# Second tile's partner rows loaded one shift group at a time, with semaphores of their own and per-group waits before the pair products

A Trainium2 kernel in raw Bass, reviewed for correctness before it was run.

## The reference

~~~python
import numpy as np
import jax
import jax.numpy as jnp
def _softmax(x, axis=-1):
    return jax.nn.softmax(x, axis=axis)
def _gelu(x):
    return jax.nn.gelu(x, approximate=True)
def _silu(x):
    return jax.nn.silu(x)
def _sigmoid(x):
    return jax.nn.sigmoid(x)
def _layernorm(x, axis=-1, eps=1e-05):
    m = jnp.mean(x, axis=axis, keepdims=True)
    v = jnp.var(x, axis=axis, keepdims=True)
    return (x - m) / jnp.sqrt(v + eps)
def _scatter_add(tgt, idx, src, axis=0):
    return tgt.at[idx].add(src)
def _segment_sum(src, seg, n):
    return jax.ops.segment_sum(src, seg, n)
kernel_name = 'mk_dlrm_tower_d1_rec_r8_eb191a'
def setup_inputs(seed: int=0):
    np.random.seed(seed)
    _w = jnp.asarray
    def _rec_inputs():
        import jax
        import jax.numpy as jnp
        _tk = jax.random.key(seed)
        dense_ctx = jax.random.normal(jax.random.fold_in(_tk, 190), (1024, 16), jnp.float32)
        ids = jnp.stack([jax.random.randint(jax.random.fold_in(_tk, 200 + f), (1024,), 0, v, jnp.int32) for f, v in enumerate([12500, 12500, 125000, 12500, 1000, 1250, 1250, 12500, 1250, 12500, 125000, 125000, 12500, 1000, 125000, 125000, 125000, 1000, 125000, 1250, 1250, 12500, 1000, 1000, 1000, 1000, 12500, 125000, 1250, 125000, 1000, 1250, 1000, 12500, 12500, 12500, 1250, 1250, 125000])], axis=1)
        tbl_0 = 0.05 * jax.random.normal(jax.random.fold_in(_tk, 500 + 0), (12500, 16), jnp.float32)
        tbl_1 = 0.05 * jax.random.normal(jax.random.fold_in(_tk, 500 + 1), (12500, 16), jnp.float32)
        tbl_2 = 0.05 * jax.random.normal(jax.random.fold_in(_tk, 500 + 2), (125000, 16), jnp.float32)
        tbl_3 = 0.05 * jax.random.normal(jax.random.fold_in(_tk, 500 + 3), (12500, 16), jnp.float32)
        tbl_4 = 0.05 * jax.random.normal(jax.random.fold_in(_tk, 500 + 4), (1000, 16), jnp.float32)
        tbl_5 = 0.05 * jax.random.normal(jax.random.fold_in(_tk, 500 + 5), (1250, 16), jnp.float32)
        tbl_6 = 0.05 * jax.random.normal(jax.random.fold_in(_tk, 500 + 6), (1250, 16), jnp.float32)
        tbl_7 = 0.05 * jax.random.normal(jax.random.fold_in(_tk, 500 + 7), (12500, 16), jnp.float32)
        tbl_8 = 0.05 * jax.random.normal(jax.random.fold_in(_tk, 500 + 8), (1250, 16), jnp.float32)
        tbl_9 = 0.05 * jax.random.normal(jax.random.fold_in(_tk, 500 + 9), (12500, 16), jnp.float32)
        tbl_10 = 0.05 * jax.random.normal(jax.random.fold_in(_tk, 500 + 10), (125000, 16), jnp.float32)
        tbl_11 = 0.05 * jax.random.normal(jax.random.fold_in(_tk, 500 + 11), (125000, 16), jnp.float32)
        tbl_12 = 0.05 * jax.random.normal(jax.random.fold_in(_tk, 500 + 12), (12500, 16), jnp.float32)
        tbl_13 = 0.05 * jax.random.normal(jax.random.fold_in(_tk, 500 + 13), (1000, 16), jnp.float32)
        tbl_14 = 0.05 * jax.random.normal(jax.random.fold_in(_tk, 500 + 14), (125000, 16), jnp.float32)
        tbl_15 = 0.05 * jax.random.normal(jax.random.fold_in(_tk, 500 + 15), (125000, 16), jnp.float32)
        tbl_16 = 0.05 * jax.random.normal(jax.random.fold_in(_tk, 500 + 16), (125000, 16), jnp.float32)
        tbl_17 = 0.05 * jax.random.normal(jax.random.fold_in(_tk, 500 + 17), (1000, 16), jnp.float32)
        tbl_18 = 0.05 * jax.random.normal(jax.random.fold_in(_tk, 500 + 18), (125000, 16), jnp.float32)
        tbl_19 = 0.05 * jax.random.normal(jax.random.fold_in(_tk, 500 + 19), (1250, 16), jnp.float32)
        tbl_20 = 0.05 * jax.random.normal(jax.random.fold_in(_tk, 500 + 20), (1250, 16), jnp.float32)
        tbl_21 = 0.05 * jax.random.normal(jax.random.fold_in(_tk, 500 + 21), (12500, 16), jnp.float32)
        tbl_22 = 0.05 * jax.random.normal(jax.random.fold_in(_tk, 500 + 22), (1000, 16), jnp.float32)
        tbl_23 = 0.05 * jax.random.normal(jax.random.fold_in(_tk, 500 + 23), (1000, 16), jnp.float32)
        tbl_24 = 0.05 * jax.random.normal(jax.random.fold_in(_tk, 500 + 24), (1000, 16), jnp.float32)
        tbl_25 = 0.05 * jax.random.normal(jax.random.fold_in(_tk, 500 + 25), (1000, 16), jnp.float32)
        tbl_26 = 0.05 * jax.random.normal(jax.random.fold_in(_tk, 500 + 26), (12500, 16), jnp.float32)
        tbl_27 = 0.05 * jax.random.normal(jax.random.fold_in(_tk, 500 + 27), (125000, 16), jnp.float32)
        tbl_28 = 0.05 * jax.random.normal(jax.random.fold_in(_tk, 500 + 28), (1250, 16), jnp.float32)
        tbl_29 = 0.05 * jax.random.normal(jax.random.fold_in(_tk, 500 + 29), (125000, 16), jnp.float32)
        tbl_30 = 0.05 * jax.random.normal(jax.random.fold_in(_tk, 500 + 30), (1000, 16), jnp.float32)
        tbl_31 = 0.05 * jax.random.normal(jax.random.fold_in(_tk, 500 + 31), (1250, 16), jnp.float32)
        tbl_32 = 0.05 * jax.random.normal(jax.random.fold_in(_tk, 500 + 32), (1000, 16), jnp.float32)
        tbl_33 = 0.05 * jax.random.normal(jax.random.fold_in(_tk, 500 + 33), (12500, 16), jnp.float32)
        tbl_34 = 0.05 * jax.random.normal(jax.random.fold_in(_tk, 500 + 34), (12500, 16), jnp.float32)
        tbl_35 = 0.05 * jax.random.normal(jax.random.fold_in(_tk, 500 + 35), (12500, 16), jnp.float32)
        tbl_36 = 0.05 * jax.random.normal(jax.random.fold_in(_tk, 500 + 36), (1250, 16), jnp.float32)
        tbl_37 = 0.05 * jax.random.normal(jax.random.fold_in(_tk, 500 + 37), (1250, 16), jnp.float32)
        tbl_38 = 0.05 * jax.random.normal(jax.random.fold_in(_tk, 500 + 38), (125000, 16), jnp.float32)
        _rk = jax.random.fold_in(_tk, 7)
        W_top1 = 0.05 * jax.random.normal(jax.random.fold_in(_tk, 801), (400, 512), jnp.float32)
        W_top2 = 0.0441942 * jax.random.normal(jax.random.fold_in(_tk, 802), (512, 256), jnp.float32)
        W_top3 = 0.0625 * jax.random.normal(jax.random.fold_in(_tk, 803), (256, 1), jnp.float32)
        b_top1 = jnp.zeros((512,), jnp.float32)
        b_top2 = jnp.zeros((256,), jnp.float32)
        return (dense_ctx, ids, tbl_0, tbl_1, tbl_2, tbl_3, tbl_4, tbl_5, tbl_6, tbl_7, tbl_8, tbl_9, tbl_10, tbl_11, tbl_12, tbl_13, tbl_14, tbl_15, tbl_16, tbl_17, tbl_18, tbl_19, tbl_20, tbl_21, tbl_22, tbl_23, tbl_24, tbl_25, tbl_26, tbl_27, tbl_28, tbl_29, tbl_30, tbl_31, tbl_32, tbl_33, tbl_34, tbl_35, tbl_36, tbl_37, tbl_38, W_top1, b_top1, W_top2, b_top2, W_top3)
    dense_ctx, ids, tbl_0, tbl_1, tbl_2, tbl_3, tbl_4, tbl_5, tbl_6, tbl_7, tbl_8, tbl_9, tbl_10, tbl_11, tbl_12, tbl_13, tbl_14, tbl_15, tbl_16, tbl_17, tbl_18, tbl_19, tbl_20, tbl_21, tbl_22, tbl_23, tbl_24, tbl_25, tbl_26, tbl_27, tbl_28, tbl_29, tbl_30, tbl_31, tbl_32, tbl_33, tbl_34, tbl_35, tbl_36, tbl_37, tbl_38, W_top1, b_top1, W_top2, b_top2, W_top3 = _rec_inputs()
    def _L0_rec_setup():
        import jax, jax.numpy as jnp
        import numpy as np
        B, F0, D = (256, 39, 16)
        CROSS = [128, 128, 128]
        key = jax.random.key(seed)
        k0, k1, k2, k3 = jax.random.split(key, 4)
        inputs = jax.random.normal(k0, (B, F0, D), dtype=jnp.float32)
        f0 = jax.random.normal(k1, (F0 * F0, CROSS[0]), dtype=jnp.float32) * 0.05
        f1 = jax.random.normal(k2, (CROSS[0] * F0, CROSS[1]), dtype=jnp.float32) * 0.05
        f2 = jax.random.normal(k3, (CROSS[1] * F0, CROSS[2]), dtype=jnp.float32) * 0.05
        return {'inputs': inputs, 'f0': f0, 'f1': f1, 'f2': f2}
    _L0_rec_all = _L0_rec_setup()
    _L0_rec_in = {k: v for k, v in _L0_rec_all.items() if k in ('f0', 'f1', 'f2')}
    del _L0_rec_all
    return {'dense_ctx': dense_ctx, 'ids': ids, 'tbl_0': tbl_0, 'tbl_1': tbl_1, 'tbl_2': tbl_2, 'tbl_3': tbl_3, 'tbl_4': tbl_4, 'tbl_5': tbl_5, 'tbl_6': tbl_6, 'tbl_7': tbl_7, 'tbl_8': tbl_8, 'tbl_9': tbl_9, 'tbl_10': tbl_10, 'tbl_11': tbl_11, 'tbl_12': tbl_12, 'tbl_13': tbl_13, 'tbl_14': tbl_14, 'tbl_15': tbl_15, 'tbl_16': tbl_16, 'tbl_17': tbl_17, 'tbl_18': tbl_18, 'tbl_19': tbl_19, 'tbl_20': tbl_20, 'tbl_21': tbl_21, 'tbl_22': tbl_22, 'tbl_23': tbl_23, 'tbl_24': tbl_24, 'tbl_25': tbl_25, 'tbl_26': tbl_26, 'tbl_27': tbl_27, 'tbl_28': tbl_28, 'tbl_29': tbl_29, 'tbl_30': tbl_30, 'tbl_31': tbl_31, 'tbl_32': tbl_32, 'tbl_33': tbl_33, 'tbl_34': tbl_34, 'tbl_35': tbl_35, 'tbl_36': tbl_36, 'tbl_37': tbl_37, 'tbl_38': tbl_38, 'W_top1': W_top1, 'b_top1': b_top1, 'W_top2': W_top2, 'b_top2': b_top2, 'W_top3': W_top3, 'L0_rec_f0': _L0_rec_in['f0'], 'L0_rec_f1': _L0_rec_in['f1'], 'L0_rec_f2': _L0_rec_in['f2']}
def reference(dense_ctx, ids, tbl_0, tbl_1, tbl_2, tbl_3, tbl_4, tbl_5, tbl_6, tbl_7, tbl_8, tbl_9, tbl_10, tbl_11, tbl_12, tbl_13, tbl_14, tbl_15, tbl_16, tbl_17, tbl_18, tbl_19, tbl_20, tbl_21, tbl_22, tbl_23, tbl_24, tbl_25, tbl_26, tbl_27, tbl_28, tbl_29, tbl_30, tbl_31, tbl_32, tbl_33, tbl_34, tbl_35, tbl_36, tbl_37, tbl_38, W_top1, b_top1, W_top2, b_top2, W_top3, L0_rec_f0, L0_rec_f1, L0_rec_f2):
    import jax
    import jax.numpy as jnp
    def _L0_rec_ref(inputs, f0, f1, f2):
        import jax, jax.numpy as jnp
        import numpy as np
        B, F0, D = (256, 39, 16)
        CROSS = [128, 128, 128]
        filters = [f0, f1, f2]
        x0 = inputs
        xk = inputs
        outs = []
        for W in filters:
            b, f, d = x0.shape
            g = xk.shape[1]
            z = jnp.einsum('bfd,bgd->bfgd', x0, xk).reshape(b, f * g, d)
            cur = jnp.einsum('bpd,pm->bmd', z, W)
            outs.append(cur)
            xk = cur
        result = jnp.concatenate(outs, axis=1)
        return jnp.sum(result, axis=-1)
    e = jnp.stack([tbl_0[ids[:, 0]], tbl_1[ids[:, 1]], tbl_2[ids[:, 2]], tbl_3[ids[:, 3]], tbl_4[ids[:, 4]], tbl_5[ids[:, 5]], tbl_6[ids[:, 6]], tbl_7[ids[:, 7]], tbl_8[ids[:, 8]], tbl_9[ids[:, 9]], tbl_10[ids[:, 10]], tbl_11[ids[:, 11]], tbl_12[ids[:, 12]], tbl_13[ids[:, 13]], tbl_14[ids[:, 14]], tbl_15[ids[:, 15]], tbl_16[ids[:, 16]], tbl_17[ids[:, 17]], tbl_18[ids[:, 18]], tbl_19[ids[:, 19]], tbl_20[ids[:, 20]], tbl_21[ids[:, 21]], tbl_22[ids[:, 22]], tbl_23[ids[:, 23]], tbl_24[ids[:, 24]], tbl_25[ids[:, 25]], tbl_26[ids[:, 26]], tbl_27[ids[:, 27]], tbl_28[ids[:, 28]], tbl_29[ids[:, 29]], tbl_30[ids[:, 30]], tbl_31[ids[:, 31]], tbl_32[ids[:, 32]], tbl_33[ids[:, 33]], tbl_34[ids[:, 34]], tbl_35[ids[:, 35]], tbl_36[ids[:, 36]], tbl_37[ids[:, 37]], tbl_38[ids[:, 38]]], axis=1)
    z = _L0_rec_ref(e, L0_rec_f0, L0_rec_f1, L0_rec_f2)
    z = z.reshape(z.shape[0], -1)
    h = jnp.concatenate([z, dense_ctx], axis=1)
    h = jnp.maximum(h @ W_top1 + b_top1, 0.0)
    h = jnp.maximum(h @ W_top2 + b_top2, 0.0)
    y = h @ W_top3
    return y
_drawn_inputs = setup_inputs
def setup_inputs(seed=0):
    import zlib
    import numpy as np
    out = dict(_drawn_inputs(seed))
    spreads = {'b_top1': (0.0, 0.566), 'b_top2': (0.0, 0.1)}
    factors = {'tbl_0': 4.454,
     'tbl_1': 4.719,
     'tbl_2': 4.728,
     'tbl_3': 5.007,
     'tbl_4': 4.876,
     'tbl_5': 4.884,
     'tbl_6': 4.847,
     'tbl_7': 4.815,
     'tbl_8': 4.935,
     'tbl_9': 4.569,
     'tbl_10': 5.1,
     'tbl_11': 4.552,
     'tbl_12': 4.261,
     'tbl_13': 4.464,
     'tbl_14': 4.4,
     'tbl_15': 4.824,
     'tbl_16': 5.047,
     'tbl_17': 4.797,
     'tbl_18': 5.097,
     'tbl_19': 4.865,
     'tbl_20': 4.922,
     'tbl_21': 4.914,
     'tbl_22': 4.447,
     'tbl_23': 4.604,
     'tbl_24': 4.557,
     'tbl_25': 4.516,
     'tbl_26': 4.786,
     'tbl_27': 5.022,
     'tbl_28': 4.66,
     'tbl_29': 4.95,
     'tbl_30': 4.858,
     'tbl_31': 4.302,
     'tbl_32': 4.796,
     'tbl_33': 4.766,
     'tbl_34': 4.292,
     'tbl_35': 4.626,
     'tbl_36': 4.879,
     'tbl_37': 4.841,
     'tbl_38': 4.907,
     'L0_rec_f1': 5.15,
     'L0_rec_f2': 8.0}
    for name, (base, spread) in spreads.items():
        noise = np.random.default_rng([zlib.crc32(name.encode()), seed]).standard_normal(out[name].shape)
        drawn = base * np.exp(spread * noise) if base else spread * noise
        out[name] = jnp.asarray(drawn.astype(out[name].dtype))
    for name, factor in factors.items():
        out[name] = (out[name] * factor).astype(out[name].dtype)
    return out
~~~

## The kernel before

This version passed the check below.

Parts that the change does not touch are left out, as marked.

~~~python
import concourse.bass as bass
from concourse import mybir
from contextlib import ExitStack
FP32 = mybir.dt.float32
F32R = mybir.dt.float32r
I32 = mybir.dt.int32
ALU = mybir.AluOpType
ACT = mybir.ActivationFunctionType
AX = mybir.AxisListType
B, F, D, H = 1024, 39, 16, 128
N1, N2, ND = 512, 256, 16
P = 128
BLK_B = P // D
TILE_B = 4 * BLK_B
QUADS = B // P
TILES, BLOCKS = 4, 16
COLS = 4 * P
REP = 3
FX = F + 1
SPARE = P - REP * F
PAIRK = 7
FULL = PAIRK - 1
WHOLE_SHIFTS = REP * FULL
END_FIELDS, END_SHIFTS = 10, 4
END = END_FIELDS * END_SHIFTS
LAST_ROWS = REP * END
X_AT = 320
X_LOADS, END_LOADS, WIDE_STORES, DIAG_LOADS = REP + 1, REP, 2, BLK_B
PARTNER_LOADS, LATE_LOADS = REP + 1, REP + 1 + REP
PIECES = 10
A_PIECES = [0, 2, 4, 6, 8]
D_PIECES = [1, 3, 5, 7, 9]
D_OPS = sum(min(4, F - 4 * q) for q in D_PIECES)
PARTS = 4 * len(A_PIECES)
WARM_UP = 14
TREE = 3
BANKS = 4
class Steps:
    def __init__(self, begin, lag):
        self.pair = [begin + 4 * k for k in range(PAIRK)]
        self.high = [x + 1 for x in self.pair]
        self.low = [x + 2 for x in self.pair]
        self.sum = [x + lag for x in self.pair]
        self.x_bank = begin - 2
        self.x_end = self.pair[FULL - 1] + 2
        self.cur1 = self.sum[-1] + 1
LATE = PAIRK // 2
S_USUAL, S_BEGIN = Steps(3, 7), Steps(8, 5)
S_X = 17
G_LAG = 4
G_STEP = {10 * n + 42: (0, n) for n in range(2, BLOCKS - G_LAG)}
# ... lines 52 to 59 left out
S_Y = 159
Q_HALVE, Q_FINISH, Q_HIGH, Q_LOW = 7, 8, 9, 7
S_X_HIGH, S_X_LOW = 20, 28
LAST_HALVE, LAST_FINISH = [1, 7], [2, 8]
CURS = 3
FIELDS = 4
GATHERS = (F + FIELDS - 1) // FIELDS
WIDE = F + 20
def rows_of(k):
    return P if k < FULL else LAST_ROWS
def g_made(u, at):
    late = [s for s, (back, _) in G_STEP.items() if s < at and (back == 0 or u > 0)]
    return max(0, u * BLOCKS - G_LAG) + len(late)
def x_turned(u, at):
    return min(QUADS * TILES, u * TILES + 1 + len([i for i in range(TILES) if 4 * PIECES * i + S_X <= at]))
def cin_kernel(nc, t, out):
    ctx = ExitStack()
    with ctx:
        def sb(name, shape, dt=FP32):
            return ctx.enter_context(nc.sbuf_tensor(name, shape, dt))
        def bank(name):
            return ctx.enter_context(nc.psum_tensor(name, [P, 512], FP32))
        def sem(name):
            return ctx.enter_context(nc.semaphore(name))
        ident = sb("ident", [P, P])
        w0_hi = sb("w0_hi", [P, PAIRK, H], F32R)
        w0_lo = sb("w0_lo", [P, PAIRK, H], F32R)
        take_low = sb("take_low", [P, 2])
        w1_hi = sb("w1_hi", [P, F * H], F32R)
# ... lines 89 to 101 left out
        x_rep = [sb(f"x_rep{i}", [P, COLS]) for i in range(2)]
        x_stack = sb("x_stack", [REP * F, 2 * P])
        x_end = [sb(f"x_end{i}", [LAST_ROWS, COLS]) for i in range(2)]
        partners = [sb(f"partners{i}", [P, PAIRK, COLS]) for i in range(2)]
        pairs_hi = [sb(f"pairs_hi{i}", [P, COLS], F32R) for i in range(2)]
        pairs_lo = [sb(f"pairs_lo{i}", [P, COLS], F32R) for i in range(2)]
# ... lines 108 to 116 left out
        G = sb("G", [P, TILES, FX, TILE_B])
# ... lines 118 to 126 left out
        gx_bank = bank("gx_bank")
        x_turns = [gx_bank[:, X_AT:X_AT + REP * F], gx_bank[:, X_AT + REP * F:X_AT + 4 * F]]
        h_sums = [cur1_bank[:, m * P:(m + 1) * P] for m in range(N1 // P)]
        h1_last = [pieces[m][:, 0:P] for m in range(N1 // P)]
        h2_last = [pairs[:, 0:P], gx_bank[:, 0:P]]
        w0_raw = partners[1][:, 0:2, :].rearrange("p j c -> p (j c)")[:, 0:PAIRK * H].rearrange(
            "p (k m) -> p k m", m=H)
        w0_swapped = partners[1][:, 2:4, :].rearrange("p j c -> p (j c)")[:, 0:PAIRK * H].rearrange(
            "p (k m) -> p k m", m=H)
        w1_raw = [(parts[i][:, 0:n, :], slice(i * PARTS * H, (i * PARTS + n) * H))
                  for i, n in ((0, PARTS), (1, F - PARTS))]
        shift_rows = G[:].rearrange("p t f b -> p (t f b)")[:, 0:PAIRK * P].rearrange("p (k r) -> p k r", r=P)
        first_banks = pieces + [x_bank, pairs, gx_bank]
        first_pairs = partners[0]
        spare_rows = x_diag[1][:].rearrange("p n e b f -> p (n e b f)")
        first_hi = [pairs_hi[0][:], pairs_hi[1][:], cur1_hi[1][:], spare_rows[:, 0:COLS]]
        first_lo = [pairs_lo[0][:], pairs_lo[1][:], cur1_lo[1][:], spare_rows[:, COLS:2 * COLS]]
        x_wide = t["x_wide"]
        const_loaded = sem("const_loaded")
        w0_loaded = sem("w0_loaded")
        w1_loaded = [sem(f"w1_loaded{i}") for i in range(2)]
        top_loaded = sem("top_loaded")
        ids_loaded = sem("ids_loaded")
        first_row_loaded = sem("first_row_loaded")
        w0_summed = sem("w0_summed")
        w0_hi_ready = sem("w0_hi_ready")
        w0_lo_ready = sem("w0_lo_ready")
        w1_hi_ready = sem("w1_hi_ready")
        w1_lo_ready = sem("w1_lo_ready")
        gathered = [sem(f"gathered{i}") for i in range(2)]
        rows_ready = sem("rows_ready")
        ones_set = sem("ones_set")
        x_rep_loaded = [sem(f"x_rep_loaded{i}") for i in range(2)]
        x_stack_loaded = sem("x_stack_loaded")
        x_end_loaded = [sem(f"x_end_loaded{i}") for i in range(2)]
        transposed = sem("transposed")
        x_cols_ready = sem("x_cols_ready")
        x_bank_ready = sem("x_bank_ready")
        first_partners = sem("first_partners")
        rows_stored = sem("rows_stored")
        wide_stored = sem("wide_stored")
        partners_loaded = [sem(f"partners_loaded{i}") for i in range(2)]
        partners_late = [sem(f"partners_late{i}") for i in range(2)]
        pairs_ready = sem("pairs_ready")
        pairs_hi_ready = sem("pairs_hi_ready")
        pairs_lo_ready = sem("pairs_lo_ready")
        pairs_used = sem("pairs_used")
        cur1_hi_ready = sem("cur1_hi_ready")
        cur1_lo_ready = sem("cur1_lo_ready")
        sum1_ready = sem("sum1_ready")
        l2d_ready = sem("l2d_ready")
        l2a_ready = sem("l2a_ready")
        acc_done = sem("acc_done")
        prod_done = sem("prod_done")
        tree_done = sem("tree_done")
        halved = sem("halved")
        cur2_ready = sem("cur2_ready")
        cur2_hi_ready = sem("cur2_hi_ready")
        cur2_lo_ready = sem("cur2_lo_ready")
        x_hi_ready = sem("x_hi_ready")
        x_lo_ready = sem("x_lo_ready")
        diag_cleared = sem("diag_cleared")
        x_diag_loaded = [sem(f"x_diag_loaded{i}") for i in range(2)]
        g_ready = sem("g_ready")
        g_copied = sem("g_copied")
        l3_ready = sem("l3_ready")
        l3_copied = sem("l3_copied")
        h1_ready = sem("h1_ready")
        h1_copied = sem("h1_copied")
        h2_ready = sem("h2_ready")
        h2_copied = sem("h2_copied")
        last_added = sem("last_added")
        sum2_last = sem("sum2_last")
        h1_last_ready = sem("h1_last_ready")
        h1_last_act = sem("h1_last_act")
        h1_last_dve = sem("h1_last_dve")
        h2_last_ready = sem("h2_last_ready")
        h2_last_act = sem("h2_last_act")
        h2_last_dve = sem("h2_last_dve")
        y_ready = sem("y_ready")
        y_copied = sem("y_copied")
        out_stored = sem("out_stored")
        block = ctx.enter_context(nc.Block())
# ... lines 210 to 220 left out
        def _(sp):
# ... lines 222 to 238 left out
                sp.dma_start(some, src[TILE_B:P, 0, :]).then_inc(wide_stored, 16)
                more = bass.AP(flat.tensor, flat.offset + (F + FIELDS) * COLS, [[D, P], [FIELDS * COLS, 4], [1, D]])
                sp.dma_start(more, src[:, 1:5, :]).then_inc(wide_stored, 16)
            def load_x(tile, i):
                wait(sp, pairs_ready, (tile - 1) * PAIRK)
                wait(sp, x_cols_ready, tile - 1)
                sp.wait_ge(rows_stored, (tile + 1) * 16)
                first = x_wide[bass.ds(tile, 1), 0:F, :].rearrange("o r c -> (o r) c")
                for r in range(REP):
                    sp.dma_start(x_rep[i % 2][r * F:(r + 1) * F, :], first).then_inc(x_rep_loaded[i % 2], 16)
                sp.dma_start(x_rep[i % 2][REP * F:P, :], first[0:SPARE, :]).then_inc(x_rep_loaded[i % 2], 16)
            def load_stack(tile):
                wait(sp, transposed, tile)
                first = x_wide[bass.ds(tile, 1), 0:F, :].rearrange("o r c -> (o r) c")
                for r in range(REP):
                    sp.dma_start(x_stack[r * F:(r + 1) * F, 0:P], first[:, r * P:(r + 1) * P]
                                 ).then_inc(x_stack_loaded, 16)
                sp.dma_start(x_stack[0:F, P:2 * P], first[:, REP * P:4 * P]).then_inc(x_stack_loaded, 16)
            def load_end(tile, i):
                first = x_wide[bass.ds(tile, 1), 0:F, :].rearrange("o r c -> (o r) c")
                end = first[SPARE:SPARE + 1, :]
                src = bass.AP(end.tensor, end.offset, [[0, END_SHIFTS], [COLS, END_FIELDS], [1, COLS]])
                for r in range(REP):
                    sp.dma_start(x_end[i % 2][r * END:(r + 1) * END, :], src).then_inc(x_end_loaded[i % 2], 16)
            def load_partners(tile, i, a, b, loaded):
                if tile == 2 and a == 0:
                    sp.wait_ge(pairs_lo_ready, PAIRK)
                sp.wait_ge(wide_stored, (tile + 1) * WIDE_STORES * 16)
                flat = x_wide[bass.ds(tile, 1), :, :]
                for r in range(REP):
                    src = bass.AP(flat.tensor, flat.offset + (r + a * REP) * COLS,
                                  [[COLS, F], [REP * COLS, b - a], [1, COLS]])
                    sp.dma_start(partners[i % 2][r * F:(r + 1) * F, a:b, :], src).then_inc(loaded[i % 2], 16)
                src = bass.AP(flat.tensor, flat.offset + (WHOLE_SHIFTS + a) * COLS,
                              [[COLS, SPARE], [COLS, b - a], [1, COLS]])
                sp.dma_start(partners[i % 2][REP * F:P, a:b, :], src).then_inc(loaded[i % 2], 16)
            def load_late(tile, i):
                load_end(tile, i)
                load_partners(tile, i, LATE, FULL, partners_late)
                flat = x_wide[bass.ds(tile, 1), :, :]
                src = bass.AP(flat.tensor, flat.offset + (SPARE + WHOLE_SHIFTS) * COLS,
                              [[COLS, END_SHIFTS], [COLS, END_FIELDS], [1, COLS]])
                for r in range(REP):
                    sp.dma_start(partners[i % 2][r * END:(r + 1) * END, FULL, :], src
                                 ).then_inc(partners_late[i % 2], 16)
            def load_diag(tile, i, half):
                split, used = value(sp, tile + 1), value(sp, (tile - 1) * 4 + 2 * half + 2)
                sp.wait_ge(x_lo_ready, split)
                if isinstance(tile, int) and tile == 0:
                    sp.wait_ge(diag_cleared, half + 1)
                else:
                    sp.wait_ge(g_ready, used)
                for b in range(BLK_B):
                    at = slice(b * D, (b + 1) * D)
                    sp.dma_start(x_diag[half][at, :, :, b, :].bitcast(FP32), x_split[i % 2][at, 2 * half:2 * half + 2].bitcast(FP32)
                                 ).then_inc(x_diag_loaded[half], 16)
            store_tile(0, 0)
            load_x(0, 0)
            load_stack(0)
            load_end(0, 0)
            sp.wait_ge(wide_stored, WIDE_STORES * 16)
            store_tile(1, 1)
            load_x(1, 1)
            sp.wait_ge(w0_lo_ready, 1)
            sp.wait_ge(cur1_hi_ready, 1)
            load_partners(1, 1, 0, LATE, partners_loaded)
            load_late(1, 1)
            load_stack(1)
            def quad(u, first, last):
                for i in range(TILES):
                    tile, ahead = u * TILES + i, not (last and i >= TILES - 2)
                    if ahead:
                        store_tile(tile + 2, (i + 2) % TILES)
                    load_diag(tile, i, 0)
                    if ahead:
                        load_x(tile + 2, (i + 2) % TILES)
                        load_partners(tile + 2, (i + 2) % TILES, 0, LATE, partners_loaded)
                        load_late(tile + 2, (i + 2) % TILES)
                    if ahead:
                        load_stack(tile + 2)
                    load_diag(tile, i, 1)
                    if first and i == 0:
                        load_top()
            def load_top():
                sp.dma_start(w2[:], t["w2"].rearrange("(f g) m -> g f m", g=H)).then_inc(top_loaded, 16)
                sp.dma_start(wt1[:], t["wt1"].rearrange("(k p) n -> p k n", p=P)).then_inc(top_loaded, 16)
                sp.dma_start(wt2[:], t["wt2"].rearrange("(k p) n -> p k n", p=P)).then_inc(top_loaded, 16)
                sp.dma_start(wt3[:], t["wt3"]).then_inc(top_loaded, 16)
                sp.dma_start(bt1[:], t["bt1"]).then_inc(top_loaded, 16)
                sp.dma_start(bt2[:], t["bt2"]).then_inc(top_loaded, 16)
                sp.dma_start(dense[:], t["dense"]).then_inc(top_loaded, 16)
            over_quads(sp, quad)
            sp.wait_ge(y_copied, QUADS)
            sp.dma_start(out, y).then_inc(out_stored, 16)
            sp.wait_ge(out_stored, 16)
        @block.gpsimd
        def _(pool):
            def find_rows(tile, i):
                wait(pool, gathered[i % 2], value(pool, (tile - i % 2) * GATHERS * 8))
                wait(pool, rows_stored, (tile - 1) * 16)
                wait(pool, wide_stored, (tile - 1) * WIDE_STORES * 16)
                pool.tensor_tensor(rows[i % 2][:], ids[:, bass.ds(tile, 1), :].rearrange("p o j -> p (o j)"),
                                   first_row[:], ALU.add).then_inc(rows_ready, 1)
                pool.wait_ge(rows_ready, value(pool, tile + 1))
            def gather(tile, i, j):
                pool.indirect_dma_start(
                    emb[i % 2][:, j, :], None, t["table"],
                    bass.IndirectOffsetOnAxis(ap=rows[i % 2][:, j:j + 1], axis=0)).then_inc(gathered[i % 2], 16)
            def add_parts(u, n):
# ... lines 348 to 376 left out
            def quad(u, first, last):
                for n in range(BLOCKS):
                    i, k = n // 4, n % 4
                    tile = u * TILES + i + 3
                    if first and i == 0:
                        add_parts(u, n)
                        if k == 1:
                            pool.memset(x_diag[1][:].bitcast(FP32), 0.0).then_inc(diag_cleared, 1)
                    if not (last and i >= 1):
                        for j in range(GATHERS * k // 4, GATHERS * (k + 1) // 4):
                            gather(tile, i + 3, j)
                    if k == 3 and not last:
                        find_rows(tile + 1, i + 4)
                    if last and n == BLOCKS - 1:
                        add_last_parts()
                    elif not (first and i == 0):
                        add_parts(u, n)
            over_quads(pool, quad)
        @block.scalar
        def _(act):
# ... lines 397 to 424 left out
            def copy_x_rep(tile, i):
                act.wait_ge(x_rep_loaded[i % 2], (tile - i % 2) * 8 * X_LOADS + 16 * X_LOADS)
                act.wait_ge(pairs_ready, tile * PAIRK)
                nc.scalar.activation(x_bank[:], x_rep[i % 2][:], ACT.Copy).then_inc(x_bank_ready, 1)
            def copy_x_end(tile, i):
                act.wait_ge(x_end_loaded[i % 2], (tile - i % 2) * 8 * END_LOADS + 16 * END_LOADS)
                act.wait_ge(pairs_ready, tile * PAIRK + FULL)
                nc.scalar.activation(x_bank[0:LAST_ROWS, :], x_end[i % 2][:], ACT.Copy).then_inc(x_bank_ready, 1)
            def take_first_high(k):
                rows = rows_of(k)
                act.wait_ge(pairs_ready, k + 1)
                wait(act, pairs_used, k - len(first_hi) + 1)
                nc.scalar.activation(first_hi[k % len(first_hi)][0:rows, :], first_pairs[0:rows, k, :], ACT.Copy
                                     ).then_inc(pairs_hi_ready, 1)
            def take_pairs_high(tile, i, k):
                g, buf, rows = tile * PAIRK + k, (i * PAIRK + k) % 2, rows_of(k)
                act.wait_ge(pairs_ready, g + 1)
                wait(act, pairs_used, g - 1)
                nc.scalar.activation(pairs_hi[buf][0:rows, :], pairs[0:rows, :], ACT.Copy).then_inc(pairs_hi_ready, 1)
            def copy_cur1_hi(tile, i):
                act.wait_ge(pairs_used, (tile + 1) * PAIRK)
                wait(act, l2d_ready, (tile - 1) * 4 * len(D_PIECES))
                nc.scalar.activation(cur1_hi[i % 2][:], cur1_bank[:], ACT.Copy).then_inc(cur1_hi_ready, 1)
# ... lines 448 to 478 left out
            act.wait_ge(w0_summed, 1)
            nc.scalar.activation(w0_hi[:, 0:FULL, :], w0_raw[:, 0:FULL, :], ACT.Copy)
            nc.scalar.activation(w0_lo[:, FULL, :], w0_raw[:, FULL, :], ACT.Copy).then_inc(w0_hi_ready, 1)
            for (part, cols), loaded in zip(w1_raw, w1_loaded):
                act.wait_ge(loaded, 16)
                nc.scalar.activation(w1_hi[:, cols], part.rearrange("p f m -> p (f m)"), ACT.Copy
                                     ).then_inc(w1_hi_ready, 1)
            act.wait_ge(ones_set, TILES)
            for k in range(PAIRK):
                take_first_high(k)
                if k == 0:
# ... lines 490 to 493 left out
            def quad(u, first, last):
                for i in range(TILES):
                    tile, more = u * TILES + i, not (last and i == TILES - 1)
                    for s in range(4 * PIECES):
                        n, q = 4 * i + s // PIECES, s % PIECES
                        if q in A_PIECES:
                            weigh_piece(u, n, q)
                        at = 4 * PIECES * i + s
                        steps = S_BEGIN if first and i == 0 else S_USUAL
                        if more and s == steps.x_bank:
                            copy_x_rep(tile + 1, i + 1)
                        if more and s == steps.x_end:
                            copy_x_end(tile + 1, i + 1)
                        if more and s in steps.high:
                            take_pairs_high(tile + 1, i + 1, steps.high.index(s))
                        if more and s == S_X + 1:
                            copy_x_cols(tile + 1, (i + 1) % TILES)
                        if more and s == S_X_HIGH:
                            take_x_high(tile + 1, (i + 1) % TILES)
                        if q == Q_HIGH:
# ... lines 514 to 521 left out
                        if not first:
# ... lines 523 to 528 left out
                            if at == S_Y:
                                copy_y(u - 1)
                        if more and s == steps.cur1:
                            copy_cur1_hi(tile + 1, i + 1)
            over_quads(act, quad)
            u = QUADS - 1
            copy_g(u, BLOCKS - 4)
            copy_g(u, BLOCKS - 3)
            for n in range(BLOCKS - 2, BLOCKS):
                take_cur2_high(u, n)
                copy_g(u, n)
            act.wait_ge(g_copied, QUADS * BLOCKS)
            act.wait_ge(y_ready, u)
            nc.scalar.activation(sum2.rearrange("p (t b) -> p t b", b=TILE_B), G[:, :, F, :], ACT.Copy
                                 ).then_inc(sum2_last, 1)
            act.wait_ge(l3_ready, u + 1)
            nc.scalar.activation(sum3, cur1_bank[:, 0:P], ACT.Copy).then_inc(l3_copied, 1)
            for m in (0, 2):
                act.wait_ge(h1_last_ready, m + 1)
                nc.scalar.activation(h1[:, m, :], h1_last[m], ACT.Relu, bias=bt1[:, m:m + 1]).then_inc(h1_last_act, 1)
            act.wait_ge(h2_last_ready, 1)
            act.wait_ge(h1_last_ready, N1 // P)
            nc.scalar.activation(h2[:, 0, :], h2_last[0], ACT.Relu, bias=bt2[:, 0:1]).then_inc(h2_last_act, 1)
            copy_y(u)
        @block.vector
        def _(dve):
            def sum_piece(u, n, q):
                g, i = u * BLOCKS + n, D_PIECES.index(q)
                if i == 0:
                    dve.wait_ge(prod_done, g * len(A_PIECES) + 1)
                dve.wait_ge(l2d_ready, g * len(D_PIECES) + i + 1)
                src = pieces[(n * PIECES + q) % BANKS]
                for r in range(min(4, F - 4 * q)):
                    f, e = 4 * q + r, 4 * i + r
                    acc = parts[n % 2][:, r, :]
                    if i > 0 and r % 2 == 0:
                        dve.wait_ge(acc_done, g * D_OPS + min(e - 2, D_OPS))
                    nc.vector.scalar_tensor_tensor(acc, src[:, r * H:(r + 1) * H], x_cols[n // 4][:, n % 4, f:f + 1],
                                                   acc, ALU.mult, ALU.add).then_inc(acc_done, 1)
            def make_pairs(tile, i, k):
                g, rows = tile * PAIRK + k, rows_of(k)
                if k in (0, FULL):
                    dve.wait_ge(x_bank_ready, 2 * tile - (1 if k == 0 else 0))
                if k == 0:
                    dve.wait_ge(partners_loaded[i % 2], (tile + i % 2) * 8 * PARTNER_LOADS)
                if k == LATE:
                    dve.wait_ge(partners_late[i % 2], (tile + i % 2) * 8 * LATE_LOADS)
                dve.wait_ge(pairs_lo_ready, g)
                nc.vector.tensor_tensor(pairs[0:rows, :], partners[i % 2][0:rows, k, :], x_bank[0:rows, :],
                                        ALU.mult).then_inc(pairs_ready, 1)
            def make_first_pairs(k):
                rows = rows_of(k)
                dve.wait_ge(x_rep_loaded[0], 16 * X_LOADS)
                dve.wait_ge(first_partners, k + 1)
                if k == FULL:
                    dve.wait_ge(x_end_loaded[0], 16 * END_LOADS)
                x = x_rep[0] if k < FULL else x_end[0]
                nc.vector.tensor_tensor(first_pairs[0:rows, k, :], first_banks[k][0:rows, :], x[0:rows, :],
                                        ALU.mult).then_inc(pairs_ready, 1)
            def take_low_of(hi, lo, src, k):
                rows = rows_of(k)
                if k < FULL:
                    nc.vector.tensor_tensor(lo[0:rows, :], src, hi[0:rows, :].bitcast(FP32), ALU.subtract
                                            ).then_inc(pairs_lo_ready, 1)
                else:
                    nc.vector.scalar_tensor_tensor(lo[0:rows, :], hi[0:rows, :].bitcast(FP32),
                                                   take_low[0:rows, 0:1], src, ALU.mult, ALU.add
                                                   ).then_inc(pairs_lo_ready, 1)
            def take_first_low(k):
                dve.wait_ge(pairs_hi_ready, k + 1)
                wait(dve, pairs_used, k - len(first_lo) + 1)
                take_low_of(first_hi[k % len(first_hi)], first_lo[k % len(first_lo)], first_pairs[0:rows_of(k), k, :], k)
            def take_pairs_low(tile, i, k):
                g, buf = tile * PAIRK + k, (i * PAIRK + k) % 2
                dve.wait_ge(pairs_hi_ready, g + 1)
                wait(dve, pairs_used, g - 1)
                take_low_of(pairs_hi[buf], pairs_lo[buf], pairs[0:rows_of(k), :], k)
            def take_cur1(tile, col, i):
                dve.wait_ge(cur1_hi_ready, tile + 1)
                nc.vector.tensor_tensor(cur1_lo[i % 2][:], cur1_bank[:], cur1_hi[i % 2][:].bitcast(FP32),
                                        ALU.subtract).then_inc(cur1_lo_ready, 1)
                nc.vector.tensor_reduce(sum1[:, bass.ds(col, TILE_B)],
                                        cur1_bank[:].rearrange("p (b d) -> p b d", d=D), AX.X, ALU.add
                                        ).then_inc(sum1_ready, 1)
            def add_last_parts():
                g, v, out4 = QUADS * BLOCKS - 1, parts[(BLOCKS - 1) % 2], tails[(BLOCKS - 1) % 2]
# ... lines 615 to 643 left out
            dve.wait_ge(w0_hi_ready, 1)
            nc.vector.tensor_tensor(w0_lo[:, 0:FULL, :], w0_raw[:, 0:FULL, :], w0_hi[:, 0:FULL, :].bitcast(FP32),
                                    ALU.subtract)
            nc.vector.scalar_tensor_tensor(w0_hi[:, FULL, :], w0_lo[:, FULL, :].bitcast(FP32), take_low[:, 1:2],
                                           w0_raw[:, FULL, :], ALU.mult, ALU.add).then_inc(w0_lo_ready, 1)
            for n, (part, cols) in enumerate(w1_raw):
                dve.wait_ge(w1_hi_ready, n + 1)
                nc.vector.tensor_tensor(w1_lo[:, cols], part.rearrange("p f m -> p (f m)"),
                                        w1_hi[:, cols].bitcast(FP32), ALU.subtract).then_inc(w1_lo_ready, 1)
            make_first_pairs(0)
            for k in range(1, PAIRK):
                make_first_pairs(k)
                take_first_low(k - 1)
            take_first_low(PAIRK - 1)
            take_cur1(0, 0, 0)
            take_x_low(0, 0)
            def quad(u, first, last):
                for i in range(TILES):
                    tile, more = u * TILES + i, not (last and i == TILES - 1)
                    for s in range(4 * PIECES):
                        n, q = 4 * i + s // PIECES, s % PIECES
                        if q in D_PIECES:
                            sum_piece(u, n, q)
                        if last and n == BLOCKS - 1:
                            if q in LAST_HALVE:
                                halve_tails(u, n - 2 + LAST_HALVE.index(q))
                            if q in LAST_FINISH:
                                finish_cur2(u, n - 2 + LAST_FINISH.index(q))
                        elif q in (Q_HALVE, Q_FINISH):
                            step = halve_tails if q == Q_HALVE else finish_cur2
                            if n >= 2:
                                step(u, n - 2)
                            elif not first:
                                step(u - 1, BLOCKS + n - 2)
                        steps = S_BEGIN if first and i == 0 else S_USUAL
                        if more and s in steps.pair:
                            make_pairs(tile + 1, i + 1, steps.pair.index(s))
                        if more and s in steps.low:
                            take_pairs_low(tile + 1, i + 1, steps.low.index(s))
                        if q == Q_LOW:
                            if n >= 3:
                                take_cur2_low(u, n - 3)
                            elif not first:
                                take_cur2_low(u - 1, BLOCKS + n - 3)
                        if more and s == S_X_LOW:
                            take_x_low(tile + 1, (i + 1) % TILES)
                        if more and s == steps.cur1 + 1:
                            take_cur1(tile + 1, (tile + 1) * TILE_B, i + 1)
            over_quads(dve, quad)
# ... lines 693 to 708 left out
        def _(pe):
            def transpose_x(tile, i, gs):
                pe.wait_ge(x_stack_loaded, (tile + 1) * (REP + 1) * 16)
                wait(pe, x_cols_ready, tile)
                wait(pe, g_copied, gs)
                nc.tensor.transpose(x_turns[0], x_stack[:, 0:P], ident[0:REP * F, 0:REP * F])
                nc.tensor.transpose(x_turns[1], x_stack[0:F, P:2 * P], ident[0:F, 0:F]).then_inc(transposed, 1)
            def shift_first(k):
# ... lines 717 to 722 left out
            def sum_pairs(tile, i, k):
                g, buf, rows = tile * PAIRK + k, (i * PAIRK + k) % 2, rows_of(k)
                pe.wait_ge(pairs_lo_ready, g + 1)
                if k == 0:
# ... lines 727 to 737 left out
                if tile == 0:
                    hi, lo = first_hi[k % len(first_hi)][0:rows, :], first_lo[k % len(first_lo)][0:rows, :]
                if k < FULL:
                    nc.tensor.matmul(cur1_bank[:], w0_hi[0:rows, k, :], hi, start=k == 0, stop=False)
                    nc.tensor.matmul(cur1_bank[:], w0_lo[0:rows, k, :], hi, start=False, stop=False)
                nc.tensor.matmul(cur1_bank[:], w0_hi[0:rows, k, :], lo, start=False, stop=k == PAIRK - 1
                                 ).then_inc(pairs_used, 1)
            def layer2_piece(u, n, q):
                width = min(4, F - 4 * q) * H
                dst = pieces[(n * PIECES + q) % BANKS]
                g, back = (u * BLOCKS + n, q - BANKS) if q >= BANKS else (u * BLOCKS + n - 1, q - BANKS + PIECES)
                if back in D_PIECES:
                    wait(pe, acc_done, g * D_OPS + min(4 * (D_PIECES.index(back) + 1), D_OPS))
                else:
                    wait(pe, prod_done, g * len(A_PIECES) + A_PIECES.index(back) + 1)
                lo, hi = cur1_lo[n // 4 % 2], cur1_hi[n // 4 % 2]
# ... lines 754 to 757 left out
                nc.tensor.matmul(dst[:, 0:width], lo[:, cols], w1_hi[:, ws], start=False, stop=True
                                 ).then_inc(l2d_ready if q in D_PIECES else l2a_ready, 1)
            def make_g(u, n, turned=QUADS * TILES):
                g = u * BLOCKS + n
# ... lines 762 to 818 left out
            pe.wait_ge(const_loaded, 3 * 16)
            for k in range(PAIRK):
                shift_first(k)
                if k == 1:
# ... lines 823 to 826 left out
                if k >= 3:
                    sum_pairs(0, 0, k - 3)
            for k in range(PAIRK - 3, PAIRK):
                sum_pairs(0, 0, k)
            pe.wait_ge(w1_hi_ready, 2)
            pe.wait_ge(w1_lo_ready, 2)
            warm_up(6, pieces[3])
            def quad(u, first, last):
                for i in range(TILES):
                    tile, more = u * TILES + i, not (last and i == TILES - 1)
                    pe.wait_ge(cur1_hi_ready, tile + 1)
                    pe.wait_ge(cur1_lo_ready, tile + 1)
                    for s in range(4 * PIECES):
                        n, q = 4 * i + s // PIECES, s % PIECES
                        at = 4 * PIECES * i + s
                        layer2_piece(u, n, q)
                        if more and s == S_X:
                            transpose_x(tile + 1, (i + 1) % TILES, g_made(u, at))
                        steps = S_BEGIN if first and i == 0 else S_USUAL
                        if more and s in steps.sum:
                            sum_pairs(tile + 1, i + 1, steps.sum.index(s))
                        if at in G_STEP:
# ... lines 849 to 900 left out
def kernel(**inputs):
# ... lines 902 to 905 left out
    w0 = np.asarray(inputs["L0_rec_f0"])
    one, two = np.full((PAIRK, P), -1), np.full((PAIRK, P), -1)
    for k in range(FULL):
        one[k] = np.arange(P) % F
        two[k] = one[k] + np.where(np.arange(P) < REP * F, REP * k + np.arange(P) // F, WHOLE_SHIFTS + k)
    end = np.arange(LAST_ROWS) % END
    one[FULL, 0:LAST_ROWS] = SPARE + end % END_FIELDS
    two[FULL, 0:LAST_ROWS] = SPARE + WHOLE_SHIFTS + end % END_FIELDS + end // END_FIELDS
    two %= F
    first, swapped, seen = np.zeros((PAIRK, P, H), w0.dtype), np.zeros((PAIRK, P, H), w0.dtype), {}
    for k in range(PAIRK):
        for r in range(rows_of(k)):
            a, b = one[k, r], two[k, r]
            if seen.setdefault((min(a, b), max(a, b)), (k, r % END if k == FULL else r)) == (
                    k, r % END if k == FULL else r):
                first[k, r] = w0[a * F + b]
                if a != b:
# ... lines 923 to 936 left out
    dense[0:ND] = np.asarray(inputs["dense_ctx"]).T
    shift_rows = np.zeros((P, PAIRK, P), np.float32)
    shift_rows[0:F] = i[:, None, None] == two
    def by_partition(v):
# ... lines 941 to 953 left out
    t = {k: nc.dram_tensor(f"in_{k}", v.shape, mybir.dt.from_np(v.dtype), kind="ExternalInput").ap()
         for k, v in arrays.items()}
    t["x_wide"] = nc.dram_tensor("x_wide", (B // TILE_B, WIDE, COLS), FP32, kind="Internal").ap()
    out = nc.dram_tensor("out", (1, B), FP32, kind="ExternalOutput").ap()
# ... lines 958 to 961 left out
~~~

## The change

The start-up of the pipeline waits for the second tile's partner rows in two large batches. The change issues them as six single-group loads plus the end group, so that the Vector engine can start the first pair product as soon as its own group has landed. The batches get `second_loaded` and `second_late`, the `x_stack` load moves ahead of the later groups, and groups three to five are paced by `pairs_ready`. Later tiles keep `partners_loaded` and `partners_late`, with their wait counts shifted because tile 1 no longer adds to them.

~~~diff
--- before.py
+++ after.py
@@ -166,8 +166,10 @@
         rows_stored = sem("rows_stored")
         wide_stored = sem("wide_stored")
         partners_loaded = [sem(f"partners_loaded{i}") for i in range(2)]
         partners_late = [sem(f"partners_late{i}") for i in range(2)]
+        second_loaded = [None, sem("second_loaded")]
+        second_late = sem("second_late")
         pairs_ready = sem("pairs_ready")
         pairs_hi_ready = sem("pairs_hi_ready")
         pairs_lo_ready = sem("pairs_lo_ready")
         pairs_used = sem("pairs_used")
@@ -274,14 +276,19 @@
                 sp.dma_start(partners[i % 2][REP * F:P, a:b, :], src).then_inc(loaded[i % 2], 16)
             def load_late(tile, i):
                 load_end(tile, i)
                 load_partners(tile, i, LATE, FULL, partners_late)
+                load_last_group(tile, i)
+            def load_second_group(k):
+                wait(sp, pairs_ready, PAIRK + k - 2 if k > 2 else 0)
+                load_partners(1, 1, k, k + 1, second_loaded)
+            def load_last_group(tile, i):
                 flat = x_wide[bass.ds(tile, 1), :, :]
                 src = bass.AP(flat.tensor, flat.offset + (SPARE + WHOLE_SHIFTS) * COLS,
                               [[COLS, END_SHIFTS], [COLS, END_FIELDS], [1, COLS]])
                 for r in range(REP):
                     sp.dma_start(partners[i % 2][r * END:(r + 1) * END, FULL, :], src
-                                 ).then_inc(partners_late[i % 2], 16)
+                                 ).then_inc(second_late if tile == 1 else partners_late[i % 2], 16)
             def load_diag(tile, i, half):
                 split, used = value(sp, tile + 1), value(sp, (tile - 1) * 4 + 2 * half + 2)
                 sp.wait_ge(x_lo_ready, split)
                 if isinstance(tile, int) and tile == 0:
@@ -300,11 +307,15 @@
             store_tile(1, 1)
             load_x(1, 1)
             sp.wait_ge(w0_lo_ready, 1)
             sp.wait_ge(cur1_hi_ready, 1)
-            load_partners(1, 1, 0, LATE, partners_loaded)
-            load_late(1, 1)
+            for k in range(LATE):
+                load_second_group(k)
             load_stack(1)
+            for k in range(LATE, FULL):
+                load_second_group(k)
+            load_end(1, 1)
+            load_last_group(1, 1)
             def quad(u, first, last):
                 for i in range(TILES):
                     tile, ahead = u * TILES + i, not (last and i >= TILES - 2)
                     if ahead:
@@ -568,12 +579,16 @@
             def make_pairs(tile, i, k):
                 g, rows = tile * PAIRK + k, rows_of(k)
                 if k in (0, FULL):
                     dve.wait_ge(x_bank_ready, 2 * tile - (1 if k == 0 else 0))
-                if k == 0:
-                    dve.wait_ge(partners_loaded[i % 2], (tile + i % 2) * 8 * PARTNER_LOADS)
-                if k == LATE:
-                    dve.wait_ge(partners_late[i % 2], (tile + i % 2) * 8 * LATE_LOADS)
+                if tile == 1 and k < FULL:
+                    dve.wait_ge(second_loaded[1], (k + 1) * 16 * PARTNER_LOADS)
+                if tile == 1 and k == FULL:
+                    dve.wait_ge(second_late, 16 * REP)
+                if tile > 1 and k == 0:
+                    dve.wait_ge(partners_loaded[i % 2], (tile - i % 2) * 8 * PARTNER_LOADS)
+                if tile > 1 and k == LATE:
+                    dve.wait_ge(partners_late[i % 2], (tile - i % 2) * 8 * LATE_LOADS)
                 dve.wait_ge(pairs_lo_ready, g)
                 nc.vector.tensor_tensor(pairs[0:rows, :], partners[i % 2][0:rows, k, :], x_bank[0:rows, :],
                                         ALU.mult).then_inc(pairs_ready, 1)
             def make_first_pairs(k):
~~~

## The check

The check is the build for the chip, then a run in the instruction-level simulator with its race detector on. The run must end, and the outputs must be finite and agree with the reference within bounds. The ways it can end:

A. it passes
B. a data race: two accesses to the same memory (SBUF, PSUM or DRAM) that nothing orders, a PSUM bank conflict among them
C. a semaphore race: a wait that different increments can meet, or an increment or clear that is not ordered with a wait and can change what the wait sees
D. deadlock or hang: instructions wait on each other for ever, whether the build finds the cycle, the simulator stops, or the run times out
E. NaN or inf turns up in an output or on the way
F. wrong values: finite, but they differ from the reference by more than the check allows
G. a read of memory that was never written or still holds another tile's data, or an access out of bounds
H. the build refuses the kernel: no space, an operand or instruction that the hardware rules do not allow, or a check of the builder such as low-precision accumulation
I. the chip stops the program with an error

## The review, before the run

**Later tiles, counts.** Tile 1 no longer increments `partners_loaded[1]` or `partners_late[1]`. The waits become `(tile - i % 2) * 8 * PARTNER_LOADS`. Tiles 2 and 3 need 2·8·4 = 64, which is four DMAs of 16, the first load on each parity. Tiles 4 and 5 need 128. For the late part, 2·8·7 = 112 equals four partner DMAs plus three end DMAs. `load_last_group` sends its three to `partners_late[i % 2]` for every tile but 1. These counts match.

**Reuse of `partners[1]`.** Tile 3's loads follow `load_x(3)`, which waits for `pairs_ready` ≥ 14, so all seven products of tile 1 have been read. The startup alias `w0_raw` is released by `sp.wait_ge(w0_lo_ready, 1)`, which is kept. Safe.

**Addresses.** With `a = k, b = k + 1`, each load fills one slot. The whole-shift rows start at `(r + k * REP) * COLS` and the spare rows at `(WHOLE_SHIFTS + k) * COLS`, as the batch did. The end group is unchanged. All these reads of `x_wide` follow `wide_stored` ≥ 64.

**Deadlock.** SP waits for `pairs_ready` ≥ 8, 9, 10 before groups 3, 4, 5. Products 0, 1, 2 of tile 1 are made at steps 8, 12, 16 and need `x_bank` and, of the partner groups, only groups 0 to 2. Groups 3, 4, 5 are needed at steps 20, 24, 28. `load_stack(1)` is issued before those waits, so `transpose_x(1)` at step 17 is fed. `load_end(1, 1)` precedes the copy at step 30. `store_tile(2)` and `load_diag(0, 0, 0)` move later, but nothing visible up to step 16 needs them. No cycle found.

**Symbolic tiles.** `tile == 1` and `tile > 1` may meet a loop value. `sum_pairs` already tests `tile == 0`, and `g_made` already tests `u > 0` and takes a `max`, so both kinds of comparison are in the version that passed.

**`second_late`.** Three DMAs of 16 and one wait for 48. Exact.

**`second_loaded`, the least trustworthy place.** All six groups add to the one semaphore, 64 each. `load_second_group` calls `wait(sp, pairs_ready, PAIRK + k - 2 if k > 2 else 0)`. For k = 0, 1, 2 the count is 0, so nothing separates the three groups. Twelve DMAs, worth 192 increments, can be in flight together.

The Vector engine waits `second_loaded[1] >= (k + 1) * 16 * PARTNER_LOADS`, which is 64 for group 0. That 64 can be made of increments from groups 1 and 2 while a DMA of group 0 is unfinished. The same holds for 128. Product 0 releases group 3, so groups 1 to 3 can be in flight at the wait for 128; the window stays three groups wide. Only the last wait, 384, needs every increment.

Issuing all of them from SP does not help. The Trainium skill's page "DMA: Bandwidth & Descriptors" says that DMA completion is not FIFO per issuing engine, and that two transfers in flight on one semaphore can satisfy a wait meant for the first. If that happened, `make_pairs` would read slot k of `partners[1]` while it is being written.

The old code kept this rule. Batches in flight together had separate semaphores (`partners_loaded`, `partners_late`). `sp.wait_ge(wide_stored, WIDE_STORES * 16)` stands before `store_tile(1, 1)` with no visible buffer hazard to explain it; it keeps one tile's increments apart from the next. The new groups have no such separation. A semaphore per group, or an SP wait on `second_loaded` before the next group, would close it.

**Numerics.** The arithmetic and its order are unchanged. If DMAs complete in issue order, the values are right, so the race detector would be what objects.

Chances: A 15%, B 8%, C 70%, D 3%, E 0.5%, F 1%, G 1%, H 1%, I 0.5%.

Forecast: C

## The result

The version failed with a semaphore race.

~~~text
SemaphoreRace: DVE (I-9396) waits for semaphore $131 second_loaded >= 64, which can be met by SP (I-90) (incremented it to 16), SP (I-91) (incremented it to 32), SP (I-92) (incremented it to 48), SP (I-93) (incremented it to 64) and also by SP (I-100) (incremented it to 144), SP (I-101) (incremented it to 160), SP (I-102) (incremented it to 176), SP (I-103) (incremented it to 192): on hardware the wait may pass after either.
~~~

## The repair

A later version passed the same check. Against the failing version:

~~~diff
--- before.py
+++ after.py
@@ -161,19 +161,19 @@
         x_end_loaded = [sem(f"x_end_loaded{i}") for i in range(2)]
         transposed = sem("transposed")
         x_cols_ready = sem("x_cols_ready")
         x_bank_ready = sem("x_bank_ready")
         first_partners = sem("first_partners")
         rows_stored = sem("rows_stored")
         wide_stored = sem("wide_stored")
         partners_loaded = [sem(f"partners_loaded{i}") for i in range(2)]
         partners_late = [sem(f"partners_late{i}") for i in range(2)]
-        second_loaded = [None, sem("second_loaded")]
+        second_loaded = [sem(f"second_loaded{k}") for k in range(FULL)]
         second_late = sem("second_late")
         pairs_ready = sem("pairs_ready")
         pairs_hi_ready = sem("pairs_hi_ready")
         pairs_lo_ready = sem("pairs_lo_ready")
         pairs_used = sem("pairs_used")
         cur1_hi_ready = sem("cur1_hi_ready")
         cur1_lo_ready = sem("cur1_lo_ready")
         sum1_ready = sem("sum1_ready")
         l2d_ready = sem("l2d_ready")
@@ -274,19 +274,19 @@
                 src = bass.AP(flat.tensor, flat.offset + (WHOLE_SHIFTS + a) * COLS,
                               [[COLS, SPARE], [COLS, b - a], [1, COLS]])
                 sp.dma_start(partners[i % 2][REP * F:P, a:b, :], src).then_inc(loaded[i % 2], 16)
             def load_late(tile, i):
                 load_end(tile, i)
                 load_partners(tile, i, LATE, FULL, partners_late)
                 load_last_group(tile, i)
             def load_second_group(k):
                 wait(sp, pairs_ready, PAIRK + k - 2 if k > 2 else 0)
-                load_partners(1, 1, k, k + 1, second_loaded)
+                load_partners(1, 1, k, k + 1, second_loaded[k:k + 1] * 2)
             def load_last_group(tile, i):
                 flat = x_wide[bass.ds(tile, 1), :, :]
                 src = bass.AP(flat.tensor, flat.offset + (SPARE + WHOLE_SHIFTS) * COLS,
                               [[COLS, END_SHIFTS], [COLS, END_FIELDS], [1, COLS]])
                 for r in range(REP):
                     sp.dma_start(partners[i % 2][r * END:(r + 1) * END, FULL, :], src
                                  ).then_inc(second_late if tile == 1 else partners_late[i % 2], 16)
             def load_diag(tile, i, half):
                 split, used = value(sp, tile + 1), value(sp, (tile - 1) * 4 + 2 * half + 2)
@@ -575,19 +575,19 @@
                     if i > 0 and r % 2 == 0:
                         dve.wait_ge(acc_done, g * D_OPS + min(e - 2, D_OPS))
                     nc.vector.scalar_tensor_tensor(acc, src[:, r * H:(r + 1) * H], x_cols[n // 4][:, n % 4, f:f + 1],
                                                    acc, ALU.mult, ALU.add).then_inc(acc_done, 1)
             def make_pairs(tile, i, k):
                 g, rows = tile * PAIRK + k, rows_of(k)
                 if k in (0, FULL):
                     dve.wait_ge(x_bank_ready, 2 * tile - (1 if k == 0 else 0))
                 if tile == 1 and k < FULL:
-                    dve.wait_ge(second_loaded[1], (k + 1) * 16 * PARTNER_LOADS)
+                    dve.wait_ge(second_loaded[k], 16 * PARTNER_LOADS)
                 if tile == 1 and k == FULL:
                     dve.wait_ge(second_late, 16 * REP)
                 if tile > 1 and k == 0:
                     dve.wait_ge(partners_loaded[i % 2], (tile - i % 2) * 8 * PARTNER_LOADS)
                 if tile > 1 and k == LATE:
                     dve.wait_ge(partners_late[i % 2], (tile - i % 2) * 8 * LATE_LOADS)
                 dve.wait_ge(pairs_lo_ready, g)
                 nc.vector.tensor_tensor(pairs[0:rows, :], partners[i % 2][0:rows, k, :], x_bank[0:rows, :],
                                         ALU.mult).then_inc(pairs_ready, 1)
~~~

## Which parts matter

Each of these was run through the same check:

- only the part of the repair at lines 170 to 170 (from `second_loaded = [None, sem("second_loaded")]`) of the failing version: failed with a semaphore race ("SemaphoreRace: DVE (I-9396) waits for semaphore $132 second_loaded1 >= 64, which can be met by SP (I-90) (incremented it to 16), SP (I-91) (incremented it to 32), SP (I-92) (incremented it to 48), SP (I-93) (incremented it to 64) and also by SP (I-100) (incremented it to 144), SP (I-101) (incremented it to 160), SP (I-102) (incremented it to 176), SP (I-103) (incremented it to 192): on hardware the wait may pass after either.")
- the repair without its part at lines 283 to 283 (from `load_partners(1, 1, k, k + 1, second_loaded)`) of the failing version: deadlocked ("DeadlockException: Deadlock detected! / simulate(): machine quiescent with 14 timeline(s) still parked — deadlock: /   core 0 I-110: parked on SemWait { wait: SyncWait { sync_type: semaphore, id: 138, ant_name: Some("pairs_ready"), wait_mode: sem_ge_imm, wait_value: Some(8), wait_reg: None }, receive_overhead_ns: 0 }")
- the repair without its part at lines 584 to 584 (from `dve.wait_ge(second_loaded[1], (k + 1) * 16 * PARTNER_LOADS)`) of the failing version: deadlocked ("DeadlockException: Deadlock detected! / simulate(): machine quiescent with 11 timeline(s) still parked — deadlock: /   core 0 I-116: parked on SemWait { wait: SyncWait { sync_type: semaphore, id: 138, ant_name: Some("pairs_ready"), wait_mode: sem_ge_imm, wait_value: Some(9), wait_reg: None }, receive_overhead_ns: 0 }")

## Why

**The lines.** The failing version gives six groups one semaphore, `second_loaded = [None, sem("second_loaded")]`. `load_partners(1, 1, k, k + 1, second_loaded)` picks `loaded[i % 2]`, which is index 1 for every k. Each group is four DMAs of 16, so each adds 64. The Vector engine tells the groups apart only by the running total: `dve.wait_ge(second_loaded[1], (k + 1) * 16 * PARTNER_LOADS)`.

**The order of events.** For k = 0, 1, 2 the SP queue has nothing to wait for between groups: the `pairs_ready` count is 0 and the `wide_stored` wait inside `load_partners` asks the same value each time. Twelve DMAs, worth 192, can therefore be in flight when the Vector engine reaches its first wait, for 64.

In issue order the increments run 16 to 64 for group 0, 80 to 128 for group 1 and 144 to 192 for group 2. The tool names I-90 to I-93 at 16 to 64, which is group 0, and I-100 to I-103 at 144 to 192, which is group 2. The gap between them holds group 1's four DMAs.

Nothing orders group 2's increments after the wait for 64, so they too can supply that count. The list ends at 192 because group 3 waits for `pairs_ready` ≥ 8. The eighth product is tile 1's product 0, made only after the wait for 64.

**The repair.** Three edits work as one unit:

- `second_loaded = [sem(f"second_loaded{k}") for k in range(FULL)]` makes one semaphore per group.
- `second_loaded[k:k + 1] * 2` puts group k's semaphore at both list positions, so `loaded[i % 2]` selects it.
- `dve.wait_ge(second_loaded[k], 16 * PARTNER_LOADS)` waits for 64, the whole sum that semaphore ever receives.

A wait equal to the full sum needs every one of its own increments, and no other group can add to it. This cures the ordering and does not merely quiet the check.

**The part runs.** With the first edit alone, all groups still use index 1, and the same race returns under the name `second_loaded1`.

Without the second edit, all increments go to `second_loaded1`. In code order, SP's wait for `pairs_ready` ≥ 8 stands before group 3, and the count of 8 comes from product 0 of tile 1. That product waits for `second_loaded[0]` ≥ 64, which nothing increments, so SP stays parked at 8.

Without the third edit, product 0 passes on group 1's 64. Product 1 then asks `second_loaded[1]` for 128, which gets only 64. SP's wait for 9 stands before group 4, and the count of 9 would come from product 1, so SP stays parked there.

**Unrelated lines.** `second_late`, the earlier `load_stack(1)`, the `pairs_ready` pacing and the new counts for tiles above 1 are the same in the version that passed.

**Not settled.** The report stops at the first wait. By the same arithmetic the waits for 128, 192, 256 and 320 were open too; only 384 needs every increment. Why group 1 is missing from the message is not shown, nor whether any value in the simulation was wrong.

## On a chip

Yes, harm is possible: each of products 0 to 4 could read its `partners[1]` slot before all the rows have landed, and the first slots still hold start-up weights through `w0_raw` and `w0_swapped`, so the result would be silently wrong. This rests on the code and on the Trainium skill's page "DMA: Bandwidth & Descriptors", which says completion is not FIFO per issuing engine and reports stale partitions on trn2 when two in-flight DMAs shared a semaphore. How often it would strike here is not shown.

## The review in hindsight

The forecast was right, in letter and in cause. The deciding step was to turn "For k = 0, 1, 2 the count is 0, so nothing separates the three groups" into "Twelve DMAs, worth 192 increments", and to set that against the wait for 64. The tool's list ends at the same 192. The review also saw that issue from one queue does not order completion, while the cumulative counts lean on the assumption that it does.

Of its two remedies, "A semaphore per group" is what the passing version does. The other, an SP wait on `second_loaded` before the next group, was not run; by the code it would keep the transfers of successive groups from overlapping.

Its counts for tiles 2 and later, and its finding of no cycle, are supported by the passing version, which leaves those lines as they were.

One remark stands apart from the forecast: that the `wide_stored` wait before `store_tile(1, 1)` is there to keep one tile's increments apart. It reads plausibly, but no run tests it and the forecast did not need it.

## What to carry to other kernels

When one batch of DMAs is split into smaller pieces, check whether the consumer now waits for partial totals of one semaphore. A wait for a running count is sound only if no later DMA on that semaphore can add to it before every DMA the count stands for has landed; otherwise give each piece its own semaphore and wait for its full sum. When a semaphore becomes a list, follow the index on both sides: here, changing only the incrementing side or only the waiting side turned the race into a deadlock.
